# A change to a kernel

A Trainium2 kernel in raw Bass. Each change is traced through the code before it is run; then its result is given, and at the end why.

## The inputs

From the reference program:

~~~python
kernel_name = 'mk_conv_attn_hybrid_d4_conv_nchw128_r4_ca248a'
~~~

The reference program's inputs, by name, type and shape:

~~~text
x: float32 [16, 32, 16, 16]
L0_conv_A: float32 [16, 16]
L0_conv_Bm: float32 [16, 64]
L0_conv_Cm: float32 [64, 16]
L0_conv_D: float32 [64]
L0_conv_W_in: float32 [64, 32]
L0_conv_b_in: float32 [64]
L0_conv_W_out: float32 [32, 64]
L0_conv_b_out: float32 [32]
L0_conv_gamma: float32 [32]
L0_conv_beta: float32 [32]
L1_conv_w1: float32 [16, 32]
L1_conv_b1: float32 [16]
L1_conv_a1: float32 []
L1_conv_w2: float32 [16, 32]
L1_conv_b2: float32 [16]
L1_conv_a2: float32 []
L1_conv_wa: float32 [32, 32]
L1_conv_ba: float32 [32]
L1_conv_aa: float32 []
L2_attn_wq: float32 [32, 32]
L2_attn_wk: float32 [32, 32]
L2_attn_wv: float32 [32, 32]
L2_attn_wo: float32 [32, 32]
L2_attn_lora_A_q: float32 [8, 32]
L2_attn_lora_B_q: float32 [32, 8]
L2_attn_lora_A_k: float32 [8, 32]
L2_attn_lora_B_k: float32 [32, 8]
L2_attn_lora_A_v: float32 [8, 32]
L2_attn_lora_B_v: float32 [32, 8]
L2_ffn_W: float32 [32, 32]
L2_ffn_V: float32 [32, 32]
L2_ffn_gamma: float32 [32]
L2_ffn_beta: float32 [32]
L3_attn_fwd_in_proj: float32 [32, 164]
L3_attn_fwd_conv_w: float32 [96, 4]
L3_attn_fwd_conv_b: float32 [96]
L3_attn_fwd_A_log: float32 [4]
L3_attn_fwd_dt_bias: float32 [4]
L3_attn_fwd_D: float32 [4]
L3_attn_fwd_norm_w: float32 [64]
L3_attn_fwd_out_proj: float32 [64, 32]
L3_attn_bwd_in_proj: float32 [32, 164]
L3_attn_bwd_conv_w: float32 [96, 4]
L3_attn_bwd_conv_b: float32 [96]
L3_attn_bwd_A_log: float32 [4]
L3_attn_bwd_dt_bias: float32 [4]
L3_attn_bwd_D: float32 [4]
L3_attn_bwd_norm_w: float32 [64]
L3_attn_bwd_out_proj: float32 [64, 32]
L3_ffn_ffn_w1: float32 [33, 19, 32, 128]
L3_ffn_ffn_b1: float32 [33, 19, 128]
L3_ffn_ffn_w2: float32 [33, 19, 128, 32]
L3_ffn_ffn_b2: float32 [33, 19, 32]
L3_ffn_wq: float32 [33, 19, 32, 32]
L3_ffn_wk: float32 [33, 19, 32, 32]
L3_ffn_wv: float32 [33, 19, 32, 32]
L3_ffn_wo: float32 [33, 19, 32, 32]
L3_ffn_attn_mask: bool [33, 19]
L3_ffn_ffn_mask: bool [33, 19]
~~~

## The kernel

This version passes the check below. Parts that the changes do not touch are left out, as marked.

~~~python
from contextlib import ExitStack
import numpy as np
import concourse.bass as bass
from concourse import mybir
ALU = mybir.AluOpType
ACT = mybir.ActivationFunctionType
F32 = mybir.dt.float32
BF16 = mybir.dt.bfloat16
U32 = mybir.dt.uint32
I32 = mybir.dt.int32
AX = mybir.AxisListType.X
P = 128
B, C, T = 16, 32, 256
G = P // C
J = B // G
N = J * T
HALF = N // 2
# ... lines 18 to 24 left out
NB, NOPS, HID = 33, 19, 128
ARENA = 31232
STATES = B * (T + 1)
# ... lines 28 to 32 left out
assert np.prod(STEPS) >= NB
# ... lines 34 to 66 left out
def hybrid_block(nc, x, weights, consts, w1, w2_biases, wq, wk, wv, wo, attn_mask, ffn_mask, out):
    with ExitStack() as ctx:
        def sb(name, shape, dt=F32):
            return ctx.enter_context(nc.sbuf_tensor(name, shape, dt))
        class Signals(dict):
            def __missing__(self, what):
                self[what] = ctx.enter_context(nc.semaphore("s_" + what.replace(" ", "_")))
                return self[what]
        s = Signals()
        class Chain:
            def __init__(self, eng, sem):
                self.eng, self.sem, self.n = eng, sem, 0
            def __call__(self, ins):
                self.n += 1
                ins.then_inc(self.sem, 1)
                self.eng.wait_ge(self.sem, self.n)
        ps = ctx.enter_context(nc.psum_tensor("ps", [P, 8, HALF], F32))
        wsb = sb("wsb", [P, NW])
        csb = sb("csb", [P, NC], BF16)
# ... lines 86 to 91 left out
        def CB_pair(first, second):
            assert CCOL[first][0] + CCOL[first][1] == CCOL[second][0]
            return csb[:, CCOL[first][0]:CCOL[second][0] + CCOL[second][1]]
        def banks(a, b):
            return ps[:, a:b, :].rearrange("p a b -> p (a b)")
        X = sb("X", [P, N])
        xc = sb("xc", [P, N])
        sq = sb("sq", [P, N])
        sigma = sb("sigma", [P, J * TT * G])
        xn = sb("xn", [P, N])
        u_w = sb("u_w", [P, P])
        g1 = sb("g1", [P, P])
        g2 = sb("g2", [P, P])
        d_wout = sb("d_wout", [E2, P])
        z_b = sb("z_b", [E2, 1])
        u_b = sb("u_b", [P, 1])
        o_b = sb("o_b", [P, 1])
        bn6 = sb("bn6", [P, J, 6])
        mv = sb("mv", [P, J, 2])
        rstd = sb("rstd", [P, J])
        prob = sb("prob", [P, 2, 3 * HALF])
        prob6 = prob[:].rearrange("p a (b c) -> p (a b) c", c=HALF)
        oat = sb("oat", [P, N])
        lora = sb("lora", [P, 3, P])
        den = sb("den", [P, N])
        vt = sb("vt", [P, J * TT, P])
        arena = sb("arena", [P, ARENA])
        states = arena[:, ARENA - STATES:].rearrange("p (g j t) -> p g j t", g=G, j=J)
        class Arena:
            def __init__(self):
                self.at = 0
            def __call__(self, *dims):
                n = int(np.prod(dims))
                v = arena[:, self.at:self.at + n]
                self.at += n
                assert self.at <= ARENA - STATES
# ... lines 128 to 131 left out
        at = Arena()
        pr = at(3, N)
        pm = at(3, N)
# ... lines 135 to 137 left out
        at = Arena()
        wqkv = sb("wqkv", [P, 3, P])
        wrot = sb("wrot", [P, 2, P])
        qk = at(2, N)
        qrs = at(N)
# ... lines 143 to 145 left out
        nm = sb("nm", [P, 2, P], BF16)
        fst = sb("fst", [P, 8])
        at = Arena()
# ... lines 149 to 154 left out
        bp = at(N)
        cp = at(N)
# ... lines 157 to 166 left out
        c3 = sb("c3", [P, J, T + 1], BF16)
        by_token = sb("by_token", [P, HEADS * N], BF16)
        low = lambda t: t.bitcast(BF16).rearrange("p (a n) -> p a n", n=N)
        key_side = ((low(xc[:]), low(sq[:])), (low(den[:]), low(vt[:].rearrange("p a b -> p (a b)"))))
        prob_flat = prob[:].rearrange("p a b -> p (a b)")
        query_side = (by_token[:].rearrange("p (h n) -> p h n", h=HEADS), low(prob_flat[:, 0:2 * N]))
        projected = prob_flat[:, 2 * N:3 * N]
        xr = x.rearrange("(j g) c h w -> (g c) j (h w)", g=G)
        Xj = X[:].rearrange("p (j t) -> p j t", j=J)
        def halves(t):
            return [t[:, h * HALF:(h + 1) * HALF] for h in range(2)]
        def norm_tensor(pe, n):
            for h in range(2):
                pe.wait_ge(s["X ready"], n + 1)
                nc.tensor.matmul(ps[:, h, :], W("centre"), halves(X)[h], start=True, stop=True).then_inc(s["centred"], 1)
            for h in range(2):
                pe.wait_ge(s["squares"], 2 * n + h + 1)
                nc.tensor.matmul(ps[:, 6 + h, :], W("block"), halves(sq)[h], start=True, stop=True).then_inc(s["variance"], 1)
        def norm_vector(dve, n):
            for h in range(2):
                dve.wait_ge(s["1/sigma"], 2 * n + h + 1)
                nc.vector.tensor_tensor(halves(xn)[h], halves(sq)[h], ps[:, h, :], ALU.mult).then_inc(s["normalised"], 1)
        def norm_scalar(act, n):
            if n in (0, 3):
                act.preload_act_table_set(EXP_LN)
            for h in range(2):
                act.wait_ge(s["centred"], 2 * n + h + 1)
                nc.scalar.activation(halves(sq)[h], ps[:, h, :], ACT.Square, scale=C ** -0.5).then_inc(s["squares"], 1)
            for h in range(2):
                act.wait_ge(s["variance"], 2 * n + h + 1)
                nc.scalar.activation(halves(sq)[h], ps[:, 6 + h, :], ACT.Ln, bias=W("eps")).then_inc(s["log variance"], 1)
                act.wait_ge(s["log variance"], 2 * n + h + 1)
                nc.scalar.activation(halves(sq)[h], halves(sq)[h], ACT.Exp, scale=-0.5).then_inc(s["1/sigma"], 1)
        xnj = xn[:].rearrange("p (j t) -> p j t", j=J)
# ... lines 201 to 243 left out
        def add_bank_out(dve, n, k):
            dve.wait_ge(s["bank out"], BANKS * n + k + 1)
            cols = Xj[:, :, STEP_BANK * k:STEP_BANK * (k + 1)]
            return nc.vector.tensor_tensor(cols, cols, ps[:, k, 0:P].rearrange("p (j t) -> p j t", j=J), ALU.add)
        def gate(dve, link, d, j):
            dve.wait_ge(s["M products"], 3 * B * d + 12 * (j + 1))
            link(nc.vector.scalar_tensor_tensor(yg[:, j, :], xf[:, j, :], W(("fwd", "bwd")[d] + "_D"), ps[:, 6 + j % 2, :],
                                                ALU.mult, ALU.add))
            dve.wait_ge(s["M z"], 4 * (d + 1))
            nc.vector.tensor_tensor(yg[:, j, :], yg[:, j, :], zf[:, j, :], ALU.mult).then_inc(s["M y"], 1)
        def decay_part(link, d, part):
            rows, dst = cs[ROWS * d:ROWS * (d + 1), :, :], c3[ROWS * part:ROWS * (part + 1), :, :]
            link(nc.vector.tensor_copy(dst, rows))
            if part < 2:
                link(nc.vector.tensor_tensor(rows, rows, dst, ALU.subtract))
        def decay_operand(d, k):
            sums = c3[:, :, 1 - d:1 - d + T]
            if k < G:
                return nc.vector.tensor_scalar(key_side[d][k // 2][:, k % 2, :].rearrange("p (j t) -> p j t", j=J), sums,
                                               W("key_rows")[:, k:k + 1], W("query_ones")[:, k:k + 1], ALU.mult, ALU.add)
            h = k - G
            return nc.vector.tensor_scalar(query_side[d][:, h, :].rearrange("p (j t) -> p j t", j=J), sums,
                                           W("query_rows")[:, h:h + 1], W("key_minus_ones")[:, h:h + 1], ALU.mult, ALU.add)
        at = Arena()
        arriving = at(HID + C + 2)
# ... lines 269 to 274 stand in the diff
        rq = at(2, N)
        rkz = at(G, J, T)
        rmb = at(J * TT * G)
        h0 = sb("h0", [C, C])
        best = sb("best", [1, 8])
        op_at = sb("op_at", [1, 8], U32)
        masks = at(2 * NB * NOPS)[0:1, :].bitcast(I32).rearrange("p (m e) -> p m e", m=2)
        scratch = prob[0:1].rearrange("p a b -> p (a b)")
        following = scratch[:, 0:(NB + 1) * NOPS * 3].rearrange("p (n o w) -> p n o w", n=NB + 1, w=3)
# ... lines 284 to 292 stand in the diff
            after = [eng.alloc_register(r) for r in ("next_block", "next_attention_mask", "next_ffn_mask")] if pick is not None else []
            for r in after:
                eng.reg_mov(r, 0)
            eng.wait_ge(s["op picked"], 1)
            eng.reg_load(op, op_at[0:1, 0:1])
            eng.reg_load([at, use_a, use_f], acting[0:1, bass.ds(nc.s_assert_within(eng.snap(op), 0, NOPS - 1) * 3, 3)])
            def look(to):
# ... lines 300 to 331 stand in the diff
        def _(sp):
            sp.dma_start(Xj, xr).then_inc(s["x loaded"], 16)
            l0 = COL["L1_w1T"][0]
            sp.dma_start(wsb[:, 0:l0], weights[:, 0:l0]).then_inc(s["L0 weights loaded"], 16)
            sp.dma_start(wsb[:, l0:], weights[:, l0:]).then_inc(s["weights loaded"], 16)
            sp.dma_start(csb[:], consts).then_inc(s["consts loaded"], 16)
            sp.dma_start(masks[:, 0, :], attn_mask.rearrange("(a n) o -> a (n o)", a=1)).then_inc(s["masks loaded"], 16)
            sp.dma_start(masks[:, 1, :], ffn_mask.rearrange("(a n) o -> a (n o)", a=1)).then_inc(s["masks loaded"], 16)
            sp.wait_ge(s["M weights"], 1)
            sp.wait_ge(s["normalised"], 8)
            for i in range(K):
# ... lines 343 to 365 stand in the diff
            pe.wait_ge(s["L0 weights loaded"], 16)
            nc.tensor.matmul(ps[:, 4, 0:P], W("L0_W_in", E2), W("L0_BmT", E2), start=True, stop=True)
            nc.tensor.matmul(ps[:, 4, P:2 * P], W("L0_Cm", E2), W("L0_W_outT", E2), start=True, stop=True)
            nc.tensor.matmul(ps[0:E2, 5, 0:1], W("L0_W_inT", C), W("L0_beta", C), start=True, stop=True).then_inc(s["L0 folds"], 1)
            pe.wait_ge(s["L0 z bias"], 1)
# ... lines 371 to 374 left out
            pe.wait_ge(s["L0 weights"], 1)
# ... lines 376 to 378 left out
            for h in range(2):
                nc.tensor.matmul(ps[:, 6 + h, :], g2[:], halves(xn)[h], start=True, stop=True).then_inc(s["L0 skip"], 1)
            recur_tensor(pe, 0, NS, u_w[:], W("L0_AT", NS)[:, 0:NS], g1[0:NS, 0:C])
            pe.wait_ge(s["weights loaded"], 16)
# ... lines 383 to 386 left out
            for i, w in enumerate(("L1_w2T", "L1_w1T", "L1_waT")):
                for h in range(2):
                    nc.tensor.matmul(ps[:, 2 * i + h, :], W(w), halves(xn)[h], start=True, stop=True).then_inc(s["L1 proj"], 1)
# ... lines 390 to 430 left out
            pe.wait_ge(s["L2 weights"], 1)
            pe.wait_ge(s["normalised"], 4)
            for i, w in enumerate((wqkv[:, 1, :], wrot[:, 1, :], wqkv[:, 0, :], wrot[:, 0, :])):
                for h in range(2):
                    mm = nc.tensor.matmul(ps[:, 2 * i + h, :], w, halves(xn)[h], start=True, stop=True)
                mm.then_inc(s["L2 proj"], 1)
            pe.wait_ge(s["L2 rotated"], 1)
            for jt in range(J * TT):
                mm = nc.tensor.matmul(ps[:, jt // 4, (jt % 4) * P:(jt % 4 + 1) * P], xn[:, jt * P:(jt + 1) * P], wqkv[:, 2, :],
# ... lines 440 to 445 left out
            for u in range(UNITS + 5):
                if u < UNITS:
# ... lines 448 to 454 left out
                    if part == 0:
                        nc.tensor.matmul(bank, CB("identb"), CB("mask_above").unsqueeze(1).to_broadcast([P, HEADS, P]),
# ... lines 457 to 460 left out
                    else:
# ... lines 462 to 464 left out
                        mm = nc.tensor.matmul(bank.rearrange("p (h k) -> p h k", h=2)[:, :, P:T], CB("identb"),
                                              CB("mask_above").unsqueeze(1).to_broadcast([P, 2, P]), start=False, stop=True)
# ... lines 467 to 496 left out
            for h in range(2):
                nc.tensor.matmul(ps[:, 4 + h, :], W("F_WT"), halves(xn)[h], start=True, stop=True).then_inc(s["F proj"], 1)
# ... lines 499 to 506 left out
            for h in range(2):
                mm = nc.tensor.matmul(ps[0:2 * ROWS, 4 + h, :], W("M_dtW"), halves(xn)[h], start=True, stop=True)
# ... lines 509 to 517 left out
            def project_z(d):
                for gp in range(2):
                    for h in range(2):
                        nc.tensor.matmul(ps[:, 2 * gp + h, :], W(("fwd", "bwd")[d] + "_z")[:, gp * P:(gp + 1) * P], halves(xn)[h],
# ... lines 522 to 541 left out
            pe.wait_ge(s["M weights"], 1)
# ... lines 543 to 550 left out
            for d in range(2):
# ... lines 552 to 583 left out
                for n in range(3 * B + 4):
                    if n < 3 * B:
# ... lines 586 to 588 left out
                        count = 3 * B * d + n
                        if count >= 4:
                            pe.wait_ge(s["M decay"], count - 3)
                        diag = st_ == tt_
                        if diag:
                            nc.tensor.matmul(ps[:, n % 4, :], CB("identb"),
                                             CB("mask_below" if d == 0 else "mask_above").unsqueeze(1).to_broadcast([P, HEADS, P]),
# ... lines 596 to 612 left out
                    if n >= 5 and n % 2 == 1:
# ... lines 614 to 617 left out
                        first = part == (0 if tt_ == 0 else 1 + d)
# ... lines 619 to 623 left out
                        for i in range(2):
                            for one in range(2):
                                g = (b + one) % G
                                for pair in range(2):
                                    h = 2 * pair + i
                                    rows = slice(E2 * one + C * pair, E2 * one + C * (pair + 1))
                                    mm = nc.tensor.matmul(ps[rows, 6 + j % 2, c0:c0 + P], xdt[:, j * TT + st_, g, h, :],
                                                          gram[:, (m + one) % 6, h * P:(h + 1) * P],
                                                          start=(first and i == 0), stop=(last and i == 1))
# ... lines 633 to 635 left out
                        project_last(0)
            pe.wait_ge(s["M gram"], 6 * B)
            for j in range(1, J):
                project_last(j)
            for h in range(2):
                pe.wait_ge(s["X halves"], h + 1)
# ... lines 642 to 648 stand in the diff
                    for h in range(2):
                        mm = nc.tensor.matmul(ps[:, 2 * m + h, :], wbd[:, m, :], halves(xn)[h], start=True, stop=True)
                    mm.then_inc(s["R proj"], 1)
                pe.wait_ge(s["R copied"], n * 3 + 3)
                for jt in range(J * TT):
                    mm = nc.tensor.matmul(ps[:, 6 + jt // 4, (jt % 4) * P:(jt % 4 + 1) * P], oat[:, jt * P:(jt + 1) * P],
# ... lines 655 to 671 left out
                for b in range(B + 1):
                    if b < B:
# ... lines 674 to 676 left out
                        for kt in range(TT):
                            nc.tensor.matmul(ps[:, b % 4, kt * T:(kt + 1) * T], rkz[:, g, j, kt * P:(kt + 1) * P], q[:, j, :],
                                             start=(kt == 0), stop=False)
                            for qt in range(TT):
                                row = (j * TT + qt) * G + g
                                for part in range(2):
                                    c0 = kt * T + qt * P
                                    mm = nc.tensor.matmul(ps[:, b % 4, c0:c0 + P],
                                                          CB("identb", rows)[:, row:row + 1].to_broadcast([rows, P]),
# ... lines 686 to 694 left out
                                             start=(kt == 0), stop=(kt == TT - 1))
                            mm = nc.tensor.matmul(ps[C * g:C * g + C, 6 + j // 2, cols], W("ones32"), pk,
                                                  start=(kt == 0), stop=(kt == TT - 1))
                        mm.then_inc(s["R pv"], 1)
                pe.wait_ge(s["R attended"], n + 1)
                for h in range(2):
# ... lines 701 to 707 stand in the diff
                nc.tensor.matmul(ps[0:1, 7, P:P + C], token_hidden, w2s, start=True, stop=False)
                nc.tensor.matmul(ps[0:1, 7, P:P + C], b2s, W("ident")[:, 0:C], start=False, stop=True).then_inc(s["R first out"], 1)
                pe.wait_ge(s["normalised"], 10)
                for k in range(2 * G):
                    h, rows = k // G, slice(C * (k % G), C * (k % G) + C)
                    if k == 2 * G - 1:
                        pe.wait_ge(s["op picked"], step + 1)
                    nc.tensor.matmul(ps[:, k, :], w1s[rows, :], halves(xn)[h][rows, :], start=True, stop=True)\
                        .then_inc(s["R hidden"], 1)
                for h in range(2):
                    for name in ("R relu scalar", "R relu vector"):
                        pe.wait_ge(s[name], n * 4 + (2 * h + 2))
                    for g in range(G):
                        nc.tensor.matmul(ps[C * g:C * g + C, h, :], w2s, hidden[:, G * h + g, :], start=True, stop=True)\
                            .then_inc(s["R ffn out"], 1)
            routed("tensor", pe, attention, feed_forward)
        @block.scalar
        def _(act):
# ... lines 726 to 795 left out
            act.wait_ge(s["M dt steps"], 1)
# ... lines 797 to 807 left out
            def sigmas(d):
                for h in range(2):
                    act.wait_ge(s["M mean squares"], 2 * d + h + 1)
                    nc.scalar.activation(halves(oat)[h], halves(oat)[h] if d == 0 else ps[:, 4 + h, :], ACT.Ln, bias=W("eps"))\
                        .then_inc(s["M log"], 1)
                    act.wait_ge(s["M log"], 2 * d + h + 1)
                    nc.scalar.activation(halves(oat)[h], halves(oat)[h], ACT.Exp, scale=-0.5).then_inc(s["M sigma"], 1)
# ... lines 815 to 824 left out
            for d in range(2):
# ... lines 826 to 837 left out
                if d == 1:
                    for h in range(2):
                        act.wait_ge(s["M mean squares"], h + 1)
                        nc.scalar.activation(halves(oat)[h], ps[:, 4 + h, :], ACT.Copy).then_inc(s["M mean squares saved"], 1)
# ... lines 842 to 848 left out
                for n in range(3 * B):
                    count = 3 * B * d + n
                    act.wait_ge(s["M exponent"], count + 1)
                    if count >= 3:
                        act.wait_ge(s["M gram"], count - 2)
# ... lines 854 to 866 left out
                sigma_last(j)
            for h in range(2):
                act.wait_ge(s["centred"], 8 + h + 1)
                nc.scalar.activation(halves(sq)[h], ps[:, h, :], ACT.Square, scale=C ** -0.5).then_inc(s["squares"], 1)
                act.wait_ge(s["variance"], 8 + h + 1)
# ... lines 872 to 878 stand in the diff
                act.wait_ge(s["R values turned"], n + 1)
                nc.scalar.activation(vt[:].rearrange("p a b -> p (a b)"), banks(6, 8), ACT.Copy).then_inc(s["R values by token"], 1)
                for b in range(B):
                    act.wait_ge(s["R scores T"], n * B + (b + 1))
# ... lines 883 to 889 stand in the diff
                    act.wait_ge(s["R hidden"], n * 8 + (k + 1))
                    nc.scalar.activation(hidden[:, k, :], ps[:, k, :], ACT.Relu, bias=b1s).then_inc(s["R relu scalar"], 1)
            routed("scalar", act, attention, feed_forward)
        @block.vector
        def _(dve):
            link = Chain(dve, s["vector step"])
            dve.wait_ge(s["x loaded"], 16)
            nc.vector.memset(states[:, :, :, 0:1], 0.0).then_inc(s["X ready"], 1)
            dve.wait_ge(s["L0 weights loaded"], 16)
            nc.vector.tensor_scalar(d_wout[:], W("L0_W_outT", E2), W("L0_D", E2), None, ALU.mult).then_inc(s["L0 d_wout"], 1)
            dve.wait_ge(s["L0 folds"], 1)
            nc.vector.tensor_tensor(z_b[:], W("L0_b_in", E2), ps[0:E2, 5, 0:1], ALU.add).then_inc(s["L0 d_wout"], 1)
# ... lines 902 to 907 left out
            nc.vector.tensor_tensor(o_b[:], W("L0_b_out"), ps[:, 5, 1:2], ALU.add).then_inc(s["L0 weights"], 1)
            norm_vector(dve, 0)
            def bias_bank(k):
                dve.wait_ge(s["bank filled"], fills(0, k, G))
                nc.vector.tensor_scalar(ps[0:NS, k, :], ps[0:NS, k, :], u_b[0:NS], None, ALU.add).then_inc(s["bank biased"], 1)
            bias_bank(0)
            for h in range(2):
                dve.wait_ge(s["L0 skip"], h + 1)
                nc.vector.scalar_tensor_tensor(halves(X)[h], ps[:, 6 + h, :], o_b[:], halves(X)[h], ALU.add, ALU.add)\
                    .then_inc(s["L0 skip added"], 1)
            dve.wait_ge(s["L0 skip added"], 2)
            bias_bank(1)
            dve.wait_ge(s["masks loaded"], 32)
# ... lines 921 to 935 stand in the diff
                    add_bank_out(dve, 0, k - 1)
                if 0 < k < BANKS - 1:
                    bias_bank(k + 1)
            link(add_bank_out(dve, 0, BANKS - 1))
            for j in range(J):
                ins = nc.vector.bn_stats(bn6[:, j, :], Xj[:, j, :])
            link(ins)
# ... lines 943 to 946 left out
            link(nc.vector.tensor_copy(lora[:].rearrange("p a b -> p (a b)"), ps[:, 0, 0:3 * P]))
            dve.wait_ge(s["gn sigma"], 1)
            for j in range(J):
                ins = nc.vector.tensor_scalar(xn[:, j * T:(j + 1) * T], Xj[:, j, :], mv[:, j, 0:1], rstd[:, j:j + 1],
                                              ALU.subtract, ALU.mult)
            ins.then_inc(s["gn done"], 1)
            for i, w in enumerate("qkv"):
                link(nc.vector.scalar_tensor_tensor(wqkv[:, i, :], lora[:, i, :], 2.0,
                                                    W("block"), ALU.mult, ALU.mult))
                link(nc.vector.tensor_tensor(wqkv[:, i, :], wqkv[:, i, :], W(f"L2_w{w}T"), ALU.add))
# ... lines 957 to 961 left out
            ins.then_inc(s["L2 weights"], 1)
            def prelu(i, slope):
                dve.wait_ge(s["L1 biased"], i + 1)
                link(nc.vector.tensor_scalar(pm[:, i, :], pr[:, i, :], 0.0, W(slope), ALU.min, ALU.mult))
                nc.vector.scalar_tensor_tensor(pm[:, i, :], pr[:, i, :], 0.0, pm[:, i, :], ALU.max, ALU.add)\
# ... lines 967 to 974 left out
            for b in range(B + 1):
                if b < B:
# ... lines 977 to 979 left out
                    link(nc.vector.reduce_max(softmax1[:, b % 3, 0, :], ps[:, b % 3, :].rearrange("p (q k) -> p q k", q=TT), AX))
                    nc.vector.tensor_scalar(softmax1[:, b % 3, 1, :], softmax1[:, b % 3, 0, :], -1.0, None, ALU.mult)\
                        .then_inc(s["L1 minus max"], 1)
                if b >= 1:
                    v = b - 1
                    dve.wait_ge(s["L1 exp"], v + 1)
                    link(nc.vector.reciprocal(softmax1[:, v % 3, 3, :], softmax1[:, v % 3, 2, :]))
                    rows = by_query1[:, v % 3, :].rearrange("p (q k) -> p q k", q=TT)
                    nc.vector.tensor_tensor(rows, rows, softmax1[:, v % 3, 3, :].unsqueeze(2).to_broadcast([P, TT, T]), ALU.mult)\
                        .then_inc(s["L1 probabilities"], 1)
            for h in range(2):
                dve.wait_ge(s["L1 pv"], J // 2 * (h + 1))
                ins = nc.vector.tensor_tensor(halves(X)[h], halves(X)[h], ps[:, 6 + h, :], ALU.add)
            ins.then_inc(s["X ready"], 1)
            norm_vector(dve, 1)
            for i in range(2):
                dve.wait_ge(s["L2 proj"], 2 * i + 2)
                angle = [W(t).unsqueeze(1).to_broadcast([P, J, T]) for t in ("cos", "sin")]
# ... lines 998 to 1000 left out
                link(nc.vector.tensor_tensor(qrs.rearrange("p (j t) -> p j t", j=J), angle[1], bank[1], ALU.mult))
                ins = nc.vector.tensor_tensor(dst, dst, qrs, ALU.add)
# ... lines 1003 to 1010 left out
            for u in range(UNITS + 6):
# ... lines 1012 to 1015 left out
                if u < UNITS:
# ... lines 1017 to 1020 left out
                    link(nc.vector.reduce_max(softmax[:, u % 3, 0, 0:heads], ps[:, u % 3, :].rearrange("p (h k) -> p h k", h=heads), AX))
                    nc.vector.tensor_scalar(softmax[:, u % 3, 1, 0:heads], softmax[:, u % 3, 0, 0:heads], -HD ** -0.5, None, ALU.mult)\
                        .then_inc(s["L2 minus max"], 1)
                if u >= 1 and u - 1 < UNITS:
# ... lines 1025 to 1027 left out
                    link(nc.vector.reciprocal(softmax[:, v % 3, 3, 0:heads], softmax[:, v % 3, 2, 0:heads]))
                    rows = by_query[:, v % 3, :].rearrange("p (h k) -> p h k", h=heads)
                    nc.vector.tensor_tensor(rows, rows, softmax[:, v % 3, 3, 0:heads].unsqueeze(2)
                                            .to_broadcast([P, heads, HALF // heads]), ALU.mult).then_inc(s["L2 probabilities"], 1)
# ... lines 1032 to 1037 left out
                if u >= 8 and (u - 8) % 3 == 0:
                    b = (u - 8) // 3
                    dve.wait_ge(s["L2 out"], b + 1)
                    rows = X[C * (b % G):C * (b % G) + C, (b // G) * T:(b // G + 1) * T]
                    ins = nc.vector.tensor_tensor(rows, rows, ps[C * (b % G):C * (b % G) + C, 6 + b % 2, T:2 * T], ALU.add)
                    ins.then_inc(s["L2 added"] if b < B - 1 else s["X ready"], 1)
# ... lines 1044 to 1047 left out
            link(ins)
            link(nc.vector.bn_aggr(fst[:, 0:2], bn6[:, 0:2, :].rearrange("p a b -> p (a b)")))
            nc.vector.scalar_tensor_tensor(fst[:, 1:2], fst[:, 0:1], fst[:, 0:1], fst[:, 1:2], ALU.mult, ALU.add)\
                .then_inc(s["F row stats"], 1)
            dve.wait_ge(s["F stats"], 1)
            link(nc.vector.tensor_copy(fst[:, 2:4], ps[:, 6, 0:2]))
            link(nc.vector.tensor_tensor(fst[:, 4:5], fst[:, 2:3], fst[:, 2:3], ALU.mult))
            nc.vector.tensor_tensor(fst[:, 3:4], fst[:, 3:4], fst[:, 4:5], ALU.subtract).then_inc(s["F variance"], 1)
            dve.wait_ge(s["F sigma"], 1)
            link(nc.vector.tensor_tensor(fst[:, 5:6], fst[:, 3:4], W("F_gamma"), ALU.mult))
            link(nc.vector.tensor_tensor(fst[:, 6:7], fst[:, 2:3], fst[:, 5:6], ALU.mult))
            link(nc.vector.tensor_tensor(fst[:, 6:7], W("F_beta"), fst[:, 6:7], ALU.subtract))
            for tc in range(TT):
                cols = slice(tc * P, (tc + 1) * P)
                nc.vector.tensor_scalar(xn[:].rearrange("p (j t) -> p j t", j=J)[:, :, cols],
                                        banks(4, 6).rearrange("p (j t) -> p j t", j=J)[:, :, cols], fst[:, 5:6], fst[:, 6:7],
                                        ALU.mult, ALU.add).then_inc(s["F input"], 1)
            nc.vector.memset(wbc.rearrange("p a b c -> p (a b c)"), 0.0)
            nc.vector.memset(xs[:, :, :, 0:K - 1], 0.0)
            link(nc.vector.memset(xs[:, :, :, T:T + K - 1], 0.0))
# ... lines 1068 to 1074 left out
            ins.then_inc(s["M weights"], 1)
            for k in range(BANKS):
                ins = add_bank_out(dve, 1, k)
            ins.then_inc(s["X ready"], 1)
# ... lines 1079 to 1081 left out
            link(nc.vector.tensor_scalar(drow[0:rows, 0, :], ps[0:rows, 4:6, :].rearrange("p a b -> p (a b)"),
                                         W("M_dt_bias", rows), None, ALU.add))
            nc.vector.scalar_tensor_tensor(drow[0:rows, 1, :], drow[0:rows, 0, :], -1.0, drow[0:rows, 0, :], ALU.mult, ALU.min)\
                .then_inc(s["M dt steps"], 1)
            dve.wait_ge(s["M dt log"], 1)
            nc.vector.scalar_tensor_tensor(drow[0:rows, 3, :], drow[0:rows, 0, :], 0.0, drow[0:rows, 1, :], ALU.max, ALU.add)\
# ... lines 1088 to 1092 left out
            link(nc.vector.tensor_scalar(drow[0:rows, 2, :], drow[0:rows, 3, :], fst[0:rows, 4:5], W("M_sign", rows),
                                         ALU.mult, ALU.mult))
            for j in range(J):
                ins = nc.vector.tensor_tensor_scan(cs[0:rows, j, 1:T + 1], drow[0:rows, 1, 0:T], drow[0:rows, 2, j * T:(j + 1) * T],
                                                   0.0, ALU.mult, ALU.add)
            link(ins)
            for part in range(3):
                decay_part(link, 0, part)
# ... lines 1101 to 1103 left out
            def add_last(j):
# ... lines 1105 to 1107 left out
                link(nc.vector.tensor_tensor(oat[:, cols], oat[:, cols], ps[:, LAST_OUT[j], 0:T], ALU.mult))
                ins = nc.vector.tensor_tensor(X[:, cols], X[:, cols], oat[:, cols], ALU.add)
                if j % 2 == 1:
                    ins.then_inc(s["X halves"], 1)
            for d, name in enumerate(("fwd", "bwd")):
# ... lines 1113 to 1116 left out
                def times_dt(q):
                    dve.wait_ge(s["M x turned"], 4 * d + q + 1)
                    for i in range(2):
                        ins = nc.vector.tensor_tensor(
# ... lines 1121 to 1124 left out
                            [:, :, d * ROWS // 2:d * ROWS // 2 + 2 * G, i:i + 1].to_broadcast([P, 2, 2 * G, PH]), ALU.mult)
# ... lines 1126 to 1135 left out
                for n in range(3 * B):
                    count = 3 * B * d + n
                    dve.wait_ge(s["M CB"], 3 * B // 4 * d + n // 4 + 1)
                    dve.wait_ge(s["M decay"], count + 1)
                    if count >= 6:
                        dve.wait_ge(s["M products"], count - 5)
                    nc.vector.tensor_tensor(gram[:, n % 6, :].rearrange("p (h t) -> p h t", h=HEADS),
                                            decay[:, n % 3, :].rearrange("p (h t) -> p h t", h=HEADS),
                                            ps[:, 4 + n // 4 % 2, (n % 4) * P:(n % 4 + 1) * P].unsqueeze(1).to_broadcast([P, HEADS, P]),
# ... lines 1145 to 1149 left out
                    if n % 12 == 6 and n > 12:
                        gate(dve, link, d, n // 12 - 1)
                    if d == 0 and n in (6, 9, 12):
                        decay_part(link, 1, n // 3 - 2)
# ... lines 1154 to 1157 left out
                    if d == 1 and n % 12 == 8:
                        dve.wait_ge(s["M sigma"], 2)
                        cols = slice((n // 12) * T, (n // 12 + 1) * T)
                        link(nc.vector.tensor_tensor(projected[:, cols], projected[:, cols], oat[:, cols], ALU.mult))
                        ins = nc.vector.tensor_tensor(X[:, cols], X[:, cols], projected[:, cols], ALU.add)
# ... lines 1163 to 1166 left out
                gate(dve, link, d, J - 1)
            for j in range(1, J):
                add_last(j)
            def normalise(h):
                dve.wait_ge(s["1/sigma"], 8 + h + 1)
                nc.vector.tensor_tensor(halves(xn)[h], halves(sq)[h], ps[:, h, :], ALU.mult).then_inc(s["normalised"], 1)
            picks = s["first of tokens"]
            def pick(n):
                nc.vector.transpose(h0[:], xn[0:C, 0:C]).then_inc(picks, 1)
                dve.wait_ge(picks, n * 3 + 1)
                dve.sem_inc(s["vector pick step"], 1)
                nc.vector.max(best[:], h0[0:1, 0:NOPS]).then_inc(picks, 1)
                dve.wait_ge(picks, n * 3 + 2)
                dve.sem_inc(s["vector pick step"], 1)
# ... lines 1181 to 1187 stand in the diff
                                                  w4[:, m, :].unsqueeze(1).to_broadcast([P, G, C]),
                                                  W("block").rearrange("p (g c) -> p g c", g=G), ALU.mult)
                ins.then_inc(s["R attention weights spread"], 1)
                dve.wait_ge(s["R copied"], n * 3 + 2)
                for g in range(G):
                    ins = nc.vector.tensor_scalar(rkz[:, g, :, :].rearrange("p j t -> p (j t)"), rq[:, 1, :],
                                                  W("group_mask")[:, g:g + 1], None, ALU.mult)
                ins.then_inc(s["R keys"], 1)
                for b in range(B):
                    j, g = b // G, b % G
                    dve.wait_ge(s["R scores"], n * B + (b + 1))
                    nc.vector.reduce_max(rmb.rearrange("p (j q g) -> p j q g", j=J, q=TT)[:, j, :, g],
                                         ps[:, b % 4, :].rearrange("p (q k) -> p q k", q=TT), AX).then_inc(s["R max"], 1)
                dve.wait_ge(s["R max rows"], n + 1)
                rows = J * TT * G
                nc.vector.tensor_copy(rnm[:, 0, :], ps[0:rows, 4, 0:P]).then_inc(s["R max parts"], 1)
                dve.wait_ge(s["R max parts"], n * 2 + 1)
                nc.vector.tensor_tensor(rnm[:, 1, :], ps[0:rows, 4, 0:P], rnm[:, 0, :], ALU.subtract).then_inc(s["R max parts"], 1)
                for h in range(2):
                    dve.wait_ge(s["R pv"], n * B + B // 2 * (h + 1))
                    cols = slice(h * HALF, (h + 1) * HALF)
                    nc.vector.reciprocal(den[:, cols], banks(6, 8)[:, cols]).then_inc(s["R reciprocal"], 1)
                    dve.wait_ge(s["R reciprocal"], n * 2 + (h + 1))
                    ins = nc.vector.tensor_tensor(oat[:, cols], den[:, cols], banks(4, 6)[:, cols], ALU.mult)
                ins.then_inc(s["R attended"], 1)
# ... lines 1213 to 1221 stand in the diff
                dve.wait_ge(picks, step * 3 + 3)
                dve.sem_inc(s["vector pick step"], 1)
                nc.vector.max_index(op_at[:], best[:], ps[0:1, 7, P:P + NOPS]).then_inc(s["op picked"], 1)
                def relu(k):
                    dve.wait_ge(s["R hidden"], n * 8 + (k + 1))
                    nc.vector.tensor_scalar(hidden[:, k, :], ps[:, k, :], b1s, 0.0, ALU.add, ALU.max)\
                        .then_inc(s["R relu vector"], 1)
                def out_half(h):
                    dve.wait_ge(s["R ffn out"], n * 8 + 4 * (h + 1))
                    nc.vector.tensor_scalar(halves(xn)[h], ps[:, h, :], b2s, None, ALU.add).then_inc(s["R ffn written"], 1)
                relu(1)
                relu(3)
                relu(5)
                relu(7)
                look()
                out_half(0)
                out_half(1)
                dve.wait_ge(s["R ffn written"], n * 2 + 2)
            dve.sem_inc(s["R weights taken"], 1)
            normalise(0)
            dve.wait_ge(s["normalised"], 9)
# ... lines 1243 to 1251 stand in the diff
        out[C * g:C * g + w.shape[0], C * g:C * g + w.shape[1]] = w
    return out
def _slots(v):
    out = np.zeros(v.shape[:-1] + (G, C), np.float32)
    out[..., :, :v.shape[-1]] = v[..., None, :]
    return out.reshape(v.shape[:-1] + (P,))
def _pack(a):
    w = np.zeros((P, NW), np.float32)
    def put(name, v):
        at, width = COL[name]
# ... lines 1262 to 1293 left out
    for n in ("w1", "w2", "wa"):
# ... lines 1295 to 1348 left out
        at, width = CCOL[name]
# ... lines 1350 to 1359 left out
def kernel(**inputs):
# ... lines 1361 to 1364 left out
    arrays = {
        "x": np.ascontiguousarray(a["x"]),
        "weights": _pack(a),
        "consts": _pack_consts(mybir.dt.np(BF16)),
        "w1": a["L3_ffn_ffn_w1"],
        "w2_biases": np.concatenate([a["L3_ffn_ffn_w2"], a["L3_ffn_ffn_b1"][..., None], np.tile(a["L3_ffn_ffn_b2"], G)[..., None]], -1),
# ... lines 1371 to 1378 left out
~~~

## The check

Each version is built for the chip and then run in the instruction-level simulator with its race detector on. The run must end, and the outputs must be finite and agree with the reference within bounds. A version can fail by a data race, a semaphore race, a deadlock, NaN or inf, wrong values, a read of memory that it has not written, or a refusal by the build. The simulator fills memory that was never written with NaN and refuses most reads of bytes that still belong to an earlier tile. The race detector takes semaphore waits and drains, with what follows from them, as order. Queue order serves between TensorE's matmuls and transposes, except in the row-tile case below; on another engine it does not order a compute instruction's write after an earlier compute instruction's read, whatever the distance. It also counts as data races, when nothing orders them, two engines on one PSUM bank and 32-partition quadrant, reads included; two matmuls from different row tiles of one tiling mode into one bank and quadrant; and two Pool instructions in which different Q7 cores both read or both write the same 16 partitions, the cores being counted from each operand's start partition. A wait on an engine's compute instruction covers its earlier compute instructions. Most reads of SBUF or PSUM bytes last written under another tensor's name are refused, padding included.

## Change 1, to the kernel above

~~~diff
--- before.py
+++ after.py
@@ -269,6 +269,7 @@
         expert = at(HID + C + 2)
         w1s, w2s, b1s, b2s = expert[:, 0:HID], expert[:, HID:HID + C], expert[:, HID + C:HID + C + 1], expert[:, HID + C + 1:]
         token_hidden = at(1)
+        total = at(N)
         w4 = at(4, C)
         wbd = at(4, P)
         hidden = at(2 * G, HALF)
@@ -284,9 +285,12 @@
         idle = scratch[:, (NB + 1) * NOPS * 3:(NB + 1) * NOPS * 3 + NB * NOPS].rearrange("p (n o) -> p n o", n=NB)
         carried = sb("carried", [1, NOPS, 3])
         acting = sb("acting", [1, (NB + 1) * NOPS * 3], I32)
+        candidates = sb("candidates", [1, NOPS], I32)
+        first_experts = arena[:, ARENA - STATES:ARENA - STATES + NOPS * (HID + C + 2)].rearrange("p (o w) -> p o w", o=NOPS)
+        by_flat = lambda w: w.rearrange("n o c d -> (n o) c d")
         rnm = nm[0:J * TT * G]
-        def routed(name, eng, attention, feed_forward, pick=None):
-            count = [eng.alloc_register(f"n_{what}") for what in ("pick", "attention", "ffn")]
+        def routed(name, eng, attention, feed_forward, pick=None, add_up=None):
+            count = [eng.alloc_register(f"n_{what}") for what in ("pick", "attention", "ffn", "fetched")]
             for r in count:
                 eng.reg_mov(r, 0)
             op, at, use_a, use_f = (eng.alloc_register(r) for r in ("op", "block", "attention_mask", "ffn_mask"))
@@ -300,32 +304,42 @@
                 eng.wait_ge(s["op picked"], eng.snap(count[0]) + 1)
                 eng.sem_inc(s[name + " saw the pick"], 1)
                 eng.reg_load(op, op_at[0:1, 0:1])
-                entry = nc.s_assert_within(eng.snap(at) * NOPS + NOPS + eng.snap(op), 0, (NB + 1) * NOPS - 1)
+                entry = nc.s_assert_within(eng.snap(at) + eng.snap(op), 0, (NB + 1) * NOPS - 1)
                 eng.reg_load(to, acting[0:1, bass.ds(entry * 3, 3)])
-            def step():
-                i = nc.s_assert_within(eng.snap(at), 0, NB - 1)
-                o = nc.s_assert_within(eng.snap(op), 0, NOPS - 1)
+            def step(initial=False):
+                flat = nc.s_assert_within(eng.snap(at) + eng.snap(op) - NOPS, 0, NB * NOPS - 1)
                 with eng.If_ne(use_a, 0):
-                    attention(i, o, eng.snap(count[1]))
+                    attention(flat, eng.snap(count[1]))
                     eng.reg_add(count[1], count[1], 1)
                 eng.reg_add(count[0], count[0], 1)
                 with eng.If_ne(use_f, 0):
+                    if initial:
+                        source = nc.s_assert_within(eng.snap(op), 0, NOPS - 1)
+                    else:
+                        source = None
                     if pick is not None:
-                        feed_forward(i, o, eng.snap(count[2]), eng.snap(count[0]), lambda: look(after))
+                        feed_forward(flat, eng.snap(count[2]), eng.snap(count[0]), eng.snap(count[3]), source, lambda: look(after))
                     else:
-                        feed_forward(i, o, eng.snap(count[2]), eng.snap(count[0]))
+                        feed_forward(flat, eng.snap(count[2]), eng.snap(count[0]), eng.snap(count[3]), source)
                     eng.reg_add(count[2], count[2], 1)
+                    if not initial:
+                        eng.reg_add(count[3], count[3], 1)
                 if pick is not None:
                     with eng.If_eq(use_f, 0):
                         pick(eng.snap(count[0]))
                         look(after)
                     for to, r in zip((at, use_a, use_f), after):
                         eng.reg_mov(to, r)
+                    add_up()
                 else:
                     look([at, use_a, use_f])
+            limit = (NB + 1) * NOPS
+            with eng.If_lt(at, limit):
+                step(initial=True)
             outer, middle, inner = STEPS
-            with eng.Fori(0, outer), eng.If_lt(at, NB), eng.Fori(0, middle), eng.If_lt(at, NB), eng.Fori(0, inner), eng.If_lt(at, NB):
+            with eng.Fori(0, outer), eng.If_lt(at, limit), eng.Fori(0, middle), eng.If_lt(at, limit), eng.Fori(0, inner), eng.If_lt(at, limit):
                 step()
+            return count[0]
         M_BLOCKS = (((0, 0), (0, 1), (1, 1)), ((0, 0), (1, 0), (1, 1)))
         block = ctx.enter_context(nc.Block())
         @block.sync
@@ -343,23 +357,32 @@
                 for g in range(G):
                     sp.dma_start(xs[C * i:C * i + C, :, g, K - 1 - i:K - 1 - i + T],
                                  xn[C * g:C * g + C, :].rearrange("p (j t) -> p j t", j=J)).then_inc(s["M stack"], 16)
+            sp.wait_ge(s["candidates ready"], 1)
+            at = sp.alloc_register("candidate")
+            for o in range(NOPS):
+                sp.reg_load(at, candidates[0:1, o:o + 1])
+                flat = nc.s_assert_within(sp.snap(at) + (o - NOPS), 0, NB * NOPS - 1)
+                sp.dma_start(first_experts[:, o, 0:HID], by_flat(w1)[bass.ds(flat, 1), :, :]
+                             .to_broadcast([G, C, HID])).then_inc(s["first experts"], 16)
+                sp.dma_start(first_experts[:, o, HID:], by_flat(w2_biases)[bass.ds(flat, 1), :, :]
+                             .rearrange("a c d -> (a c) d")).then_inc(s["first experts"], 16)
             sp.wait_ge(s["normalised"], 9)
-            def attention(i, op, n):
+            def attention(flat, n):
                 for m, w in enumerate((wq, wk, wv, wo)):
-                    sp.dma_start(w4[:, m, :], w[bass.ds(i, 1), bass.ds(op, 1), :, :].rearrange("a b c d -> (a b) c d")
+                    sp.dma_start(w4[:, m, :], by_flat(w)[bass.ds(flat, 1), :, :]
                                  .to_broadcast([G, C, C])).then_inc(s["R attention weights"], 16)
-            def feed_forward(i, op, n, step):
-                at = (bass.ds(i, 1), bass.ds(op, 1))
-                sp.wait_ge(s["R weights taken"], n + 1)
-                sp.dma_start(arriving[:, 0:HID], w1[at[0], at[1], :, :].rearrange("a b c d -> (a b) c d").to_broadcast([G, C, HID]))\
-                    .then_inc(s["R weights"], 16)
-                sp.dma_start(arriving[:, HID:], w2_biases[at[0], at[1], :, :].rearrange("a b c d -> (a b c) d"))\
-                    .then_inc(s["R weights"], 16)
-            routed("sync", sp, attention, feed_forward)
+            def feed_forward(flat, n, step, fetched, source):
+                if source is None:
+                    sp.wait_ge(s["R weights taken"], n + 1)
+                    sp.dma_start(arriving[:, 0:HID], by_flat(w1)[bass.ds(flat, 1), :, :]
+                                 .to_broadcast([G, C, HID])).then_inc(s["R weights"], 16)
+                    sp.dma_start(arriving[:, HID:], by_flat(w2_biases)[bass.ds(flat, 1), :, :]
+                                 .rearrange("a c d -> (a c) d")).then_inc(s["R weights"], 16)
+            steps = routed("sync", sp, attention, feed_forward)
             for h in range(2):
-                sp.wait_ge(s["X final"], h + 1)
-                sp.dma_start(out.rearrange("(j g) c h w -> (g c) j (h w)", g=G)[:, 2 * h:2 * h + 2, :], Xj[:, 2 * h:2 * h + 2, :])\
-                    .then_inc(s["stored"], 16)
+                sp.wait_ge(s["R sum"], sp.snap(steps) * 2 + (h + 3))
+                sp.dma_start(out.rearrange("(j g) c h w -> (g c) j (h w)", g=G)[:, 2 * h:2 * h + 2, :],
+                             total.rearrange("p (j t) -> p j t", j=J)[:, 2 * h:2 * h + 2, :]).then_inc(s["stored"], 16)
             sp.wait_ge(s["stored"], 32)
         @block.tensor
         def _(pe):
@@ -642,7 +665,7 @@
                 nc.tensor.matmul(ps[:, h, :], W("centre"), halves(X)[h], start=True, stop=True).then_inc(s["centred"], 1)
                 pe.wait_ge(s["squares"], 8 + h + 1)
                 nc.tensor.matmul(ps[:, 6 + h, :], W("block"), halves(sq)[h], start=True, stop=True).then_inc(s["variance"], 1)
-            def attention(i, op, n):
+            def attention(flat, n):
                 pe.wait_ge(s["normalised"], 10)
                 pe.wait_ge(s["R attention weights spread"], n + 1)
                 for m in range(3):
@@ -701,7 +724,7 @@
                     mm = nc.tensor.matmul(ps[:, h, :], wbd[:, 3, :], halves(oat)[h], start=True, stop=True)
                 mm.then_inc(s["R attention out"], 1)
                 pe.wait_ge(s["R attention written"], n + 1)
-            def feed_forward(i, op, n, step):
+            def feed_forward(flat, n, step, fetched, source):
                 pe.wait_ge(s["R weights taken"], n + 2)
                 nc.tensor.matmul(ps[:, 7, 0:1], w1s[0:C, :], xn[0:C, 0:1], start=True, stop=True).then_inc(s["R first hidden"], 1)
                 pe.wait_ge(s["R first relu"], n + 1)
@@ -872,7 +895,7 @@
                 nc.scalar.activation(halves(sq)[h], ps[:, 6 + h, :], ACT.Ln, bias=W("eps")).then_inc(s["log variance"], 1)
                 act.wait_ge(s["log variance"], 8 + h + 1)
                 nc.scalar.activation(halves(sq)[h], halves(sq)[h], ACT.Exp, scale=-0.5).then_inc(s["1/sigma"], 1)
-            def attention(i, op, n):
+            def attention(flat, n):
                 for m, dst in enumerate((rq[:, 0, :], rq[:, 1, :], oat[:])):
                     act.wait_ge(s["R proj"], n * 3 + (m + 1))
                     nc.scalar.activation(dst, banks(2 * m, 2 * m + 2), ACT.Copy).then_inc(s["R copied"], 1)
@@ -883,7 +906,7 @@
                     if b >= 2:
                         act.wait_ge(s["R pv"], n * B + (b - 1))
                     nc.scalar.activation(prob[:, b % 2, 0:HALF], ps[:, b % 4, :], ACT.Exp, scale=C ** -0.5).then_inc(s["R exp"], 1)
-            def feed_forward(i, op, n, step):
+            def feed_forward(flat, n, step, fetched, source):
                 act.wait_ge(s["R first hidden"], n + 1)
                 nc.scalar.activation(token_hidden, ps[:, 7, 0:1], ACT.Relu, bias=b1s).then_inc(s["R first relu"], 1)
                 for k in range(0, 2 * G, 2):
@@ -921,15 +944,16 @@
             tables = [masks[:, m, :].rearrange("p (n o) -> p n o", n=NB) for m in range(2)]
             link(nc.vector.tensor_tensor(idle, tables[0], tables[1], ALU.max))
             for i in range(NB):
-                nc.vector.tensor_scalar(following[:, i, :, 0], idle[:, i, :], float(i), None, ALU.mult)
+                nc.vector.tensor_scalar(following[:, i, :, 0], idle[:, i, :], float((i + 1) * NOPS), None, ALU.mult)
             for m in range(2):
                 nc.vector.tensor_copy(following[:, 0:NB, :, 1 + m], tables[m])
             nc.vector.memset(following[:, NB, :, 1:3], 0.0)
-            link(nc.vector.memset(following[:, NB, :, 0], float(NB)))
+            link(nc.vector.memset(following[:, NB, :, 0], float((NB + 1) * NOPS)))
             link(nc.vector.tensor_scalar(idle, idle, -1.0, 1.0, ALU.mult, ALU.add))
             for i in reversed(range(NB)):
                 link(nc.vector.tensor_tensor(carried[:], following[:, i + 1], idle[:, i, :].unsqueeze(2).to_broadcast([1, NOPS, 3]), ALU.mult))
                 link(nc.vector.tensor_tensor(following[:, i], following[:, i], carried[:], ALU.add))
+            nc.vector.tensor_scalar(candidates[:], following[:, 0, :, 0], float(NB * NOPS), None, ALU.min).then_inc(s["candidates ready"], 1)
             link(nc.vector.tensor_copy(acting[:], following.rearrange("p n o w -> p (n o w)")))
             for k in range(BANKS):
                 if k > 0:
@@ -1181,7 +1205,7 @@
                 nc.vector.max_index(op_at[:], best[:], h0[0:1, 0:NOPS]).then_inc(picks, 1)
                 dve.wait_ge(picks, n * 3 + 3)
                 nc.vector.memset(h0[0:1, 0:1], 0.0).then_inc(s["op picked"], 1)
-            def attention(i, op, n):
+            def attention(flat, n):
                 dve.wait_ge(s["R attention weights"], n * 64 + 64)
                 for m in range(4):
                     ins = nc.vector.tensor_tensor(wbd[:, m, :].rearrange("p (g c) -> p g c", g=G),
@@ -1213,9 +1237,14 @@
                 dve.wait_ge(s["R attention out"], n + 1)
                 nc.vector.tensor_copy(xn[:], banks(0, 2)).then_inc(s["R attention written"], 1)
                 dve.wait_ge(s["R attention written"], n + 1)
-            def feed_forward(i, op, n, step, look):
-                dve.wait_ge(s["R weights"], n * 32 + 32)
-                nc.vector.tensor_copy(expert, arriving).then_inc(s["R weights taken"], 1)
+            def feed_forward(flat, n, step, fetched, source, look):
+                if source is None:
+                    dve.wait_ge(s["R weights"], fetched * 32 + 32)
+                    nc.vector.tensor_copy(expert, arriving).then_inc(s["R weights taken"], 1)
+                else:
+                    dve.wait_ge(s["first experts"], 32 * NOPS)
+                    nc.vector.tensor_copy(expert, first_experts[:, bass.ds(source, 1), :].rearrange("p a w -> p (a w)"))\
+                        .then_inc(s["R weights taken"], 1)
                 dve.wait_ge(s["R first out"], n + 1)
                 dve.sem_inc(s["vector pick step"], 1)
                 nc.vector.max(best[:], ps[0:1, 7, P:P + NOPS]).then_inc(picks, 3)
@@ -1243,9 +1272,11 @@
             pick(0)
             normalise(1)
             dve.wait_ge(s["normalised"], 10)
-            routed("vector", dve, attention, feed_forward, pick)
-            for h in range(2):
-                nc.vector.tensor_tensor(halves(X)[h], halves(X)[h], halves(xn)[h], ALU.add).then_inc(s["X final"], 1)
+            def add_up():
+                for h in range(2):
+                    nc.vector.tensor_tensor(halves(total)[h], halves(X)[h], halves(xn)[h], ALU.add).then_inc(s["R sum"], 1)
+            add_up()
+            routed("vector", dve, attention, feed_forward, pick, add_up)
 def _grouped(w):
     out = np.zeros((P, P), np.float32)
     for g in range(G):
~~~

### Trace

1. Hunks in order.
 - Arena: `total = at(N)` (1024 elements) goes between `token_hidden` and `w4`, so later pieces shift, `masks` too.
 - Setup: adds `candidates` [1, 19] I32, `first_experts` over the `states` bytes, and `by_flat`. `routed` gains `add_up` and a fourth counter.
 - `look`/`step`: `at` now holds (block+1)*NOPS. A first step is peeled off with `initial=True`, the loop limit is (NB+1)*NOPS, and `routed` returns `count[0]`.
 - Sync: 38 DMAs into `first_experts`, flat indexing of weights, and a store from `total` after waits on `R sum`.
 - Tensor and scalar: signatures only.
 - Vector tables: factors of NOPS, and `candidates` with `candidates ready`.
 - Vector feed_forward: two sources for `expert`.
 - Vector end: `add_up` replaces the final addition, and `R sum` replaces `X final`.

2. Arena space. Constants: G = 4, J = 4, N = 1024, HALF = 512, and TT = 2 since T = 256. STATES = 16*257 = 4112, so the limit is 31232-4112 = 27120. The pieces are 162+162+1+1024+128+512+4096+2048+4096+32+1254 = 13515 elements. That is below 27120, so the assert holds. `masks` now spans 12261 to 13515, clear of `states`. The tables are consumed by DVE under `link` during L0, before the L1 projections can feed arena writes.

3. Does `first_experts` fit and is its space free? 19*162 = 3078, below 4112. SP issues these DMAs after `sp.wait_ge(s["normalised"], 8)`. The eighth `normalised` follows the fourth norm, which needs the `X ready` that comes after `add_bank_out(dve, 1, k)`. Each of those waits for `bank out` from PE, so the second recurrence is over. The arena allocator never hands out bytes above ARENA-STATES. Whether an omitted line names `states` in the M block is not visible; the printed lines leave the region idle.

4. Table values. Row i, column 0 becomes (i+1)*19 where a mask is set, otherwise the value carried from row i+1; row 33 holds 646. `entry = at + op`: block 0 gives 19+op, row 1 of `acting`; block 16 gives 323+op, row 17; block 32 gives 627+op, row 33, at most 645 = (NB+1)*NOPS-1. `flat = at + op - NOPS` gives i*19+op, from 0 to 626. The stop value 646 fails `If_lt(at, limit)`. Indexing equals the old form.

5. Candidates. `tensor_scalar(candidates[:], following[:, 0, :, 0], float(NB * NOPS), None, ALU.min)` follows the last `link` on `following`. Values are at most 627, exact in fp32. A stopped column gives 627+o-19, at most 626, so the dummy fetch is in bounds. SP waits for `candidates ready` before `reg_load`. The next DVE instruction, the `acting` copy, writes other bytes, and its `link` wait also covers the read of `following`. This closes.

6. DMA shapes. `by_flat(w1)[bass.ds(flat, 1), :, :]` is [1, 32, 128] broadcast to [4, 32, 128] for 128 partitions. `w2_biases` gives (1*128) rows of 34, matching `first_experts[:, o, HID:]`. The dynamic slice on DVE is a free-dimension offset: source is 0 to 18, and partitions stay on dim 0. Both operands are SBUF. `wait_ge(s["first experts"], 32 * NOPS)` wants 608, and 38 DMAs of 16 give 608. The Trainium skill's page on DMA bandwidth and descriptors says only the full increment means the data landed; this wait demands all of it.

7. Weight handshake. DVE raises `R weights taken` to 1 before routing.
 - If the peeled step has an FFN: n = 0, DVE copies from `first_experts`, taken = 2, and PE's `n + 2` = 2 passes. The next FFN has n = 1, fetched = 0: SP waits taken >= 2 and issues 32, and DVE waits `0 * 32 + 32`. The one after has n = 2, fetched = 1: SP waits for 3, DVE for 64.
 - If the peeled step is attention only: the first FFN has n = 0, fetched = 0; SP waits for 1 and DVE for 32.
 Both paths balance.

8. Does `add_up` race on DVE? It reads `X` and `xn` and writes `total`. The first call follows `dve.wait_ge(s["normalised"], 10)`. The FFN path ends with a wait for `n * 2 + 2` on `R ffn written`, and attention ends with the wait on `R attention written`, so `xn` is complete. The next writes of `xn` come after `picks` waits (FFN) or `R max parts` waits (attention), both on later DVE instructions, which cover the earlier read. Those waits also order successive writes of `total`. PE only reads `xn` meanwhile. No race is found.

9. The final store: what value does `R sum` reach? The name is new in this diff. Its only increments are in `add_up`, `.then_inc(s["R sum"], 1)` for h = 0 and 1, so two per call. Calls: one before `routed`, and one per `step` where `pick is not None`, which is DVE only. The total after S steps is 2 + 2S.

10. What does SP wait for? `steps` is `count[0]`, set to 0 by `reg_mov` and raised once per `step` by `eng.reg_add(count[0], count[0], 1)`, the peeled step included. At the end it is S, and `sp.snap(steps)` is taken after the loops. The wait is `sp.wait_ge(s["R sum"], sp.snap(steps) * 2 + (h + 3))`.
 - S = 0: wanted 3 then 4, reached 2.
 - S = 1: wanted 5 then 6, reached 4.
 - S = 20: wanted 43 then 44, reached 42.
 - S = 33: wanted 69 then 70, reached 68.
 Even the h = 0 wait is one above the greatest value.

11. Could `count[0]` on SP be one lower than the number of DVE sums? `look` waits `op picked` >= `count[0] + 1` after the addition: S = 1 asks for 2, the initial pick plus one per step. That confirms count[0] counts each step on every engine, starting from 0. SP and DVE read the same `acting` entries, so both take the same number of steps. There is no extra `add_up` after `routed`, and the old final loop is removed. The missing increments have no source.

12. Weighing. Steps 2 to 8 leave the prefetch, the indexing, the weight handshake and the sums in order. The step 10 wait can never be met for any mask or path. SP stays before the first store, `stored` never rises, and the run is expected to stop with SP waiting. Nothing earlier on the printed lines fails, so a hang is forecast.

Verdict before the run: it deadlocks (chance of passing: 3 in 100).

### Result

The version failed with a data race.

~~~text
RaceCondition: Single-core race (core 0)
WRITE(op_at) without proper synchronization with prior op READ(op_at) which is SP_sequencer instruction #165, but this WRITE is only synchronized with SP_sequencer instructions through #162.
Prior Instruction I-501 :  SP TensorLoad wait:S[s_op_picked]>=1 out=[R[SP_op]] in=[dt.uint32@op_at_set:[[8, 1], [1, 1]]] 
Current Instruction I-9162 : DVE MaxIndex out=[dt.uint32@op_at_set:[[8, 1], [1, 8]]] in=[dt.float32@best_set:[[8, 1], [1, 8]], dt.float32@ps_set+3712:[[4096, 1], [1, 19]]]  update:S[s_op_picked]++1
~~~

## Trying a fix

The message names the vector feed_forward `max_index` write of `op_at` (I-9162) and SP's initial `reg_load(op, ...)` (I-501, sequencer #165). DVE is ordered only after SP's #162. Formerly its `R weights` wait covered DMAs that SP issued after reading `op_at`. The peeled step's `first experts` wait covers only DMAs issued before that read; `R first out` covers PE and ACT. An FFN-only first step therefore lacks SP ordering. The `source` branches set this off. SP must signal after the load; its peeled feed_forward is such a place, and later steps keep `R weights`. Step 10's separate fault remains: sums reach 2S+2, SP wants 2S+3 and 2S+4. The last two are 2S+1 and 2S+2, hence `h + 1`.

~~~diff
--- before.py
+++ after.py
@@ -379,7 +379,9 @@
                     sp.dma_start(arriving[:, HID:], by_flat(w2_biases)[bass.ds(flat, 1), :, :]
                                  .rearrange("a c d -> (a c) d")).then_inc(s["R weights"], 16)
+                else:
+                    sp.sem_inc(s["sync read first pick"], 1)
             steps = routed("sync", sp, attention, feed_forward)
             for h in range(2):
-                sp.wait_ge(s["R sum"], sp.snap(steps) * 2 + (h + 3))
+                sp.wait_ge(s["R sum"], sp.snap(steps) * 2 + (h + 1))
                 sp.dma_start(out.rearrange("(j g) c h w -> (g c) j (h w)", g=G)[:, 2 * h:2 * h + 2, :],
                              total.rearrange("p (j t) -> p j t", j=J)[:, 2 * h:2 * h + 2, :]).then_inc(s["stored"], 16)
@@ -1244,4 +1246,5 @@
                 else:
                     dve.wait_ge(s["first experts"], 32 * NOPS)
+                    dve.wait_ge(s["sync read first pick"], 1)
                     nc.vector.tensor_copy(expert, first_experts[:, bass.ds(source, 1), :].rearrange("p a w -> p (a w)"))\
                         .then_inc(s["R weights taken"], 1)
~~~

SP's increment follows its `op_at` load, and DVE waits for it before `max_index`, so the race closes. Both branches test the same `use_f`, giving one increment and one wait; SP waits for nothing from the peeled FFN first, so no cycle arises. The stores now wait for 2S+1 and 2S+2, both reachable. One new semaphore replaces the dropped `X final`. A race on left-out lines remains possible, but a pass is likely. Chance of passing: 86 in 100.

The patched version passed the check.

The run confirms that the three edits together remove the race and let both stores finish, though the patched version was not run on a chip; none of them was tested alone. It cures the fault and keeps the prefetch. DVE's wait stands before the copy into `expert`, earlier than needed; by the code, just before `max_index` would do. "One new semaphore replaces the dropped `X final`" is wrong: `R sum` replaced it, and this semaphore is additional.

## Why change 1 failed

When a wait is replaced, every order that it carried and that a later access still needs must come from somewhere, not only the order on its data. Before the change, `dve.wait_ge(s["R weights"], n * 32 + 32)` told DVE both that the weights had landed and that SP had loaded the pick. The new increment stands behind the `acting` load, which already uses the `op` value, so it follows a finished read.

The second fault has its own rule: a wait on a running total may ask for no more than its increments can reach without the waiting engine going on.

The missing order is real on a chip: the Trainium skill's architecture page calls unsynchronised concurrent access a hazard. A late SP would read the second pick and fetch the wrong table entry. How often timing would expose it is not run.

The trace in hindsight. The forecast of a failure held, but it named a deadlock where the run reported a data race. Step 7 fell short at "Both paths balance." Its counts are right, but it only checked whether each wait could be met and never asked what else the replaced wait had ordered. Reading SP's `feed_forward` with `source` set shows an empty body, and no step asked how writes of `op_at` are ordered after its reads.

Step 12's "Nothing earlier on the printed lines fails" is false for that reason, and so is its claim that steps 2 to 8 leave the weight handshake in order. Step 11's "SP and DVE read the same `acting` entries" is not assured either, since an SP that reads `op_at` late would use another pick. Steps 9 and 10 recount correctly. The failing run stopped before that wait, so the predicted hang itself was never run. The patched version changes the constant to `(h + 1)` along with the new order, and passed.

To carry over. When a change swaps one wait for another on data fetched earlier, list every earlier access that the old wait ordered as well as its data, here a sequencer's register load of `op_at`, and check that each is still ordered before the next access that conflicts with it, here the write by `max_index`.
